# A change to a kernel

A Trainium2 kernel in raw Bass. Each change is traced through the code before it is run; then its result is given, and at the end why.

## The inputs

From the reference program:

~~~python
kernel_name = 'mk_metaformer_d1_conv_nchw384_r4_fc019b'
~~~

The reference program's inputs, by name, type and shape:

~~~text
x: float32 [1, 96, 48, 48]
L0_conv_w_qkv: float32 [288, 96]
L0_conv_b_qkv: float32 [288]
L0_conv_w_dw: float32 [288, 1, 3, 3]
L0_conv_b_dw: float32 [288]
L0_conv_w_proj: float32 [96, 96]
L0_conv_b_proj: float32 [96]
L0_conv_temperature: float32 [8, 1, 1]
L0_conv_a1: float32 [1]
L0_conv_a2: float32 [1]
L0_conv_a3: float32 [1]
L0_conv_a4: float32 [1]
L0_ffn_gate_w: float32 [96, 4]
L0_ffn_gate_b: float32 [4]
L0_ffn_w1: float32 [4, 96, 384]
L0_ffn_b1: float32 [4, 384]
L0_ffn_w2: float32 [4, 384, 96]
L0_ffn_b2: float32 [4, 96]
~~~

## The kernel

This version passes the check below. Parts that the changes do not touch are left out, as marked.

~~~python
import concourse.bass as bass
from concourse import mybir
from contextlib import ExitStack
F32 = mybir.dt.float32
F32R = mybir.dt.float32r
BF16 = mybir.dt.bfloat16
I32 = mybir.dt.int32
ALU = mybir.AluOpType
ACT = mybir.ActivationFunctionType
AX = mybir.AxisListType
C = 96
IMG = 48
TOK = IMG * IMG
POOL = IMG // 2
PIX = POOL * POOL
PAD = POOL + 2
HEADS = 8
DH = C // HEADS
KEEP = (DH // 2, DH * 2 // 3, DH * 3 // 4, DH * 4 // 5)
E = 4
HID = 4 * C
HT = HID // 128
NH = E * HT
CH = 384
NCH = TOK // CH
TPC = CH // 128
NT = TOK // 128
# ... lines 28 to 33 stand in the diff
HP = PIX // 2
P_QKV = 0
P_PROJ = P_QKV + 3 * C
P_GATE = P_PROJ + C
P_DW = P_GATE + E
P_BDW = P_DW + 27
P_BPROJ = P_BDW + 3
P_TEMP = P_BPROJ + 1
P_A = P_TEMP + 1
# ... lines 43 to 57 stand in the diff
            return ctx.enter_context(nc.sbuf_tensor(name, shape, dt))
        def sem(name):
            return ctx.enter_context(nc.semaphore(name))
        psum = ctx.enter_context(nc.psum_tensor("psum", [128, 8 * BANK], F32))
        def bank(b, rows=C, cols=BANK, at=0):
            return psum[0:rows, b * BANK + at:b * BANK + at + cols]
        xs = sb("xs", [C, TOK])
# ... lines 65 to 82 stand in the diff
        var = sb("var", [128, NT])
# ... lines 84 to 91 stand in the diff
        vc = sb("vc", [C, PIX])
        diag = sb("diag", [C, 9 * C])
        sqj = sb("sqj", [C, PIX])
        ssq = sb("ssq", [C, 2])
        n2 = sb("n2", [C, 2])
        n2h = sb("n2h", [C, 2])
        n2t = sb("n2t", [C, 2])
# ... lines 99 to 106 left out
        equal = sb("equal", [C, DH * DH])
        rank = sb("rank", [C, DH])
        kept = sb("kept", [C, 4 * DH])
        ksum = sb("ksum", [C, 4])
        coef = sb("coef", [C, 4])
        att = sb("att", [C, DH])
        att_blk = sb("att_blk", [C, C])
# ... lines 114 to 124 stand in the diff
        gateT = sb("gateT", [128, TOK], BF16)
        gb = sb("gb", [C, 2 * CH])
        hf = sb("hf", [128, 2 * 2 * CH])
# ... lines 128 to 137 stand in the diff
        w_split = sem("w_split")
        dve_chain = sem("dve_chain")
# ... lines 140 to 149 stand in the diff
        nmax_done, exp_done = sem("nmax_done"), sem("exp_done")
        att_ready, attT_done, attT_copied = sem("att_ready"), sem("attT_done"), sem("attT_copied")
# ... lines 152 to 159 stand in the diff
        out_done = sem("out_done")
        block = ctx.enter_context(nc.Block())
        def padded(g):
            return pooled[:, g * PAD * PAD:(g + 1) * PAD * PAD].rearrange("p (a b) -> p a b", b=PAD)
        def tap(g, t, r0=0, rows=POOL):
            dy, dx = divmod(t, 3)
            return padded(g)[:, r0 + dy:r0 + dy + rows, dx:dx + POOL]
        def grid(ap):
            return ap.rearrange("p (a b) -> p a b", b=POOL)
        def cols(ap, c, n=CH):
# ... lines 170 to 179 stand in the diff
                sp.wait_ge(acc_done, c * E + E)
                sp.dma_start(out[:, bass.ds(c * CH, CH)], cols(xs, c)).then_inc(out_done, 16)
            sp.wait_ge(out_done, 16 * NCH)
        @block.gpsimd
        def _(pool):
            chain = [0]
            def link(ins):
# ... lines 187 to 249 stand in the diff
                act.wait_ge(av_done, b + 1)
                act.activation(go[:, b * HP:(b + 1) * HP], bank(6 + b, cols=HP), ACT.Gelu).then_inc(gelu_o, 1)
            for b in range(2):
# ... lines 253 to 267 stand in the diff
                        act.activation(cols(gb, e % 2), bank(6 + e % 2, cols=CH), ACT.Copy).then_inc(gb_copied, 1)
            def chunk(c, first=False):
                for p in range(NPAIR):
                    act.wait_ge(l1_done, c * NPAIR + p + 1)
                    if not (first and p < 2):
                        act.wait_ge(h_split, 2 * (c * NPAIR + p - 1))
                    act.activation(cols(hf, p % 2, 2 * CH).rearrange("p (j n) -> p j n", n=CH),
# ... lines 275 to 282 stand in the diff
                                           psum[0:3 * E, (6 + b % 2) * BANK:(6 + b % 2) * BANK + 384].bitcast(BF16),
                                           ACT.Copy).then_inc(gT_copied, 1)
                    if p >= LAG:
                        gates(c, p - LAG)
                    elif not first:
                        gates(c - 1, p - LAG + NPAIR)
            chunk(0, True)
            with act.Fori(1, NCH) as c:
                chunk(c)
            for q in range(NPAIR - LAG, NPAIR):
                gates(NCH - 1, q)
        @block.vector
        def _(dve):
            chain = [0]
            def link(ins):
                chain[0] += 1
                ins.then_inc(dve_chain, 1)
                dve.wait_ge(dve_chain, chain[0])
            def rsqrt(y, v, nh, t):
                link(dve.tensor_scalar(y.bitcast(I32), v.bitcast(I32), -0.5, 1597463007.0, ALU.mult, ALU.add))
                link(dve.tensor_scalar(nh, v, -0.5, None, ALU.mult))
                for _ in range(3):
# ... lines 305 to 331 stand in the diff
                        "p (a y b x) -> p a b y x", y=2, b=POOL, x=2)
# ... lines 333 to 350 stand in the diff
            dve.tensor_tensor(rqt[:, :], rnorm[:, 0:1], pars[0:C, P_TEMP:P_TEMP + 1], ALU.mult).then_inc(rnorm_done, 1)
            dve.wait_ge(rnorm_done, 1)
            dve.wait_ge(rk_spread, 1)
            link(dve.tensor_tensor(rk_blk[:, :], bank(1, cols=C), cst[0:C, K_BLK:K_BLK + C], ALU.mult))
            dve.wait_ge(score_done, 1)
            link(dve.scalar_tensor_tensor(sc_blk[:, :], bank(0, cols=C), rqt[:, 0:1], rk_blk[:, :], ALU.mult, ALU.mult))
            link(dve.tensor_reduce(sc[:, :], sc_blk[:, :].rearrange("p (h d) -> p d h", d=DH), AX.X, ALU.add))
            dve.tensor_reduce(nmax[:, :], sc[:, :], AX.X, ALU.max, negate=True).then_inc(nmax_done, 1)
            other = sc[:, :].unsqueeze(1).broadcast_to([C, DH, DH])
            own = sc[:, :].unsqueeze(2).broadcast_to([C, DH, DH])
            sq3 = lambda t: t[:, :].rearrange("p (i j) -> p i j", j=DH)
            dve.tensor_tensor(sq3(above), other, own, ALU.is_gt)
            link(dve.tensor_tensor(sq3(equal), other, own, ALU.is_equal))
            link(dve.tensor_tensor(equal[:, :], equal[:, :], cst[0:C, K_TRI:K_TRI + DH * DH], ALU.mult))
            link(dve.tensor_tensor(above[:, :], above[:, :], equal[:, :], ALU.add))
            link(dve.tensor_reduce(rank[:, :], sq3(above), AX.X, ALU.add))
            dve.wait_ge(exp_done, 1)
            for i, k in enumerate(KEEP):
                ins = dve.scalar_tensor_tensor(kept[:, i * DH:(i + 1) * DH], rank[:, :], float(k), ex[:, :],
                                               ALU.is_lt, ALU.mult, accum_out=ksum[:, i:i + 1])
            link(ins)
            link(dve.reciprocal(coef[:, :], ksum[:, :]))
            link(dve.tensor_tensor(coef[:, :], coef[:, :], pars[0:C, P_A:P_A + 4], ALU.mult))
            link(dve.tensor_scalar(att[:, :], kept[:, 0:DH], coef[:, 0:1], None, ALU.mult))
            for i in range(1, 4):
                link(dve.scalar_tensor_tensor(att[:, :], kept[:, i * DH:(i + 1) * DH], coef[:, i:i + 1], att[:, :],
                                              ALU.mult, ALU.add))
            dve.tensor_tensor(att_blk[:, :].rearrange("p (h d) -> p h d", d=DH),
                              att[:, :].unsqueeze(1).broadcast_to([C, HEADS, DH]),
                              cst[0:C, K_BLK:K_BLK + C].rearrange("p (h d) -> p h d", d=DH),
                              ALU.mult).then_inc(att_ready, 1)
            dve.wait_ge(attT_done, 1)
            dve.tensor_copy(attT[:, :], bank(4, cols=C)).then_inc(attT_copied, 1)
            for b in range(2):
                dve.wait_ge(proj_ready, b + 1)
                xv = xs[:, b * TOK // 2:(b + 1) * TOK // 2].rearrange("p (a y b x) -> p y a b x", y=2, b=POOL, x=2)
# ... lines 387 to 399 stand in the diff
                link(dve.reciprocal(gm[:, :], gm[:, :]))
                link(dve.tensor_tensor(g3(gs), g3(ge), per_e(gm), ALU.mult))
# ... lines 402 to 413 stand in the diff
                link(dve.tensor_scalar(gm[:, :], gm[:, :], 1e-9, None, ALU.add))
                link(dve.reciprocal(gm[:, :], gm[:, :]))
                link(dve.tensor_tensor(g3(gate), g3(gate), per_e(gm), ALU.mult))
                part = gparts[:, :].rearrange("p (t k e) -> p t k e", k=3, e=E)
                link(dve.tensor_copy(part[:, :, 0], g3(gate)))
                link(dve.tensor_tensor(g3(gs), g3(gate), part[:, :, 0], ALU.subtract))
                link(dve.tensor_copy(part[:, :, 1], g3(gs)))
                dve.tensor_tensor(part[:, :, 2], g3(gs), part[:, :, 1], ALU.subtract).then_inc(gparts_done, 1)
            def outputs(c, q):
                for e in range(E):
                    if last_pair(e) == q:
# ... lines 425 to 428 left out
                        dve.scalar_tensor_tensor(cols(yg, e % 2), bank(4 + e % 2, cols=CH),
                                                 pars[0:C, P_B2 + e:P_B2 + e + 1], cols(gb, e % 2),
                                                 ALU.add, ALU.mult).then_inc(y_gated, 1)
            def chunk(c, first=False):
                for p in range(NPAIR):
                    n = c * NPAIR + p
                    dve.wait_ge(gelu_done, n + 1)
                    if not (first and p < HB):
                        dve.wait_ge(l2_done, 2 * (n - HB + 1))
                    h = cols(hf, p % 2, 2 * CH)
                    hi, lo = cols(h_hi, p % HB, 2 * CH), cols(h_lo, p % HB, 2 * CH)
# ... lines 440 to 446 stand in the diff
                    elif not first:
                        outputs(c - 1, p - LAG + NPAIR)
            chunk(0, True)
            with dve.Fori(1, NCH) as c:
                chunk(c)
            for q in range(NPAIR - LAG, NPAIR):
# ... lines 453 to 502 stand in the diff
                    if n >= 4:
                        pe.wait_ge(pool_done, n - 3)
# ... lines 505 to 525 stand in the diff
                                start=(j == 0), stop=(j == TB - 1))
            ins.then_inc(score_done, 1)
            pe.wait_ge(rnorm_done, 1)
            pe.matmul(bank(1, cols=C), rnorm[:, 1:2].broadcast_to([C, C]), ident[0:C, 0:C],
                      start=True, stop=True).then_inc(rk_spread, 1)
# ... lines 531 to 537 stand in the diff
            for b in range(2):
# ... lines 539 to 552 stand in the diff
                    w = slice(j * 128, (j + 1) * 128)
                    pe.matmul(o, w1_hi[:, w], cols(xn_hi, c), start=True, stop=False)
                    pe.matmul(o, w1_hi[:, w], cols(xn_lo, c), start=False, stop=False)
                    ins = pe.matmul(o, w1_lo[:, w], cols(xn_hi, c), start=False, stop=True)
# ... lines 557 to 563 stand in the diff
                                  start=True, stop=True).then_inc(gb_done, 1)
                pe.wait_ge(h_split, 2 * (c * NPAIR + q + 1))
                for j in (2 * q, 2 * q + 1):
                    e, t = divmod(j, HT)
                    if t == 0 and not (isinstance(c, int) and c == 0 and e < 2):
                        pe.wait_ge(y_gated, c * E + e - 1)
                    o = bank(4 + e % 2, cols=CH)
                    w = slice(j * C, (j + 1) * C)
                    at = (q % HB) * 2 * CH + (j % 2) * CH
                    pe.matmul(o, w2_hi[:, w], h_hi[:, at:at + CH], start=(t == 0), stop=False)
                    pe.matmul(o, w2_hi[:, w], h_lo[:, at:at + CH], start=False, stop=False)
                    ins = pe.matmul(o, w2_lo[:, w], h_hi[:, at:at + CH], start=False, stop=(t == HT - 1))
                    ins.then_inc(l2_done, 1)
            def chunk(c, first=False):
                for p in range(NPAIR):
# ... lines 579 to 585 stand in the diff
                                pe.wait_ge(gT_copied, 1)
                            dst = psum[0:3 * E, (6 + b % 2) * BANK:(6 + b % 2) * BANK + 384].bitcast(BF16)
                            for t in range(6):
                                k = b * 6 + t
# ... lines 590 to 602 stand in the diff
                chunk(c)
            for q in range(NPAIR - LAG, NPAIR):
                second_product(NCH - 1, q)
def _constants():
# ... lines 607 to 617 stand in the diff
           L0_ffn_gate_w, L0_ffn_gate_b, L0_ffn_w1, L0_ffn_b1, L0_ffn_w2, L0_ffn_b2):
    import numpy as np
    import concourse.bacc as bacc
    from concourse import mybir as mb
    from concourse.bass_utils import run_bass_kernel_spmd as run
    f = lambda a: np.ascontiguousarray(np.asarray(a))
    par = np.zeros((C + 1, P_END), np.float32)
    par[:C, P_QKV:P_QKV + 3 * C] = f(L0_conv_w_qkv).T
    par[C, P_QKV:P_QKV + 3 * C] = f(L0_conv_b_qkv)
    par[:C, P_PROJ:P_PROJ + C] = f(L0_conv_w_proj).T
    par[:C, P_GATE:P_GATE + E] = f(L0_ffn_gate_w)
    par[C, P_GATE:P_GATE + E] = f(L0_ffn_gate_b)
    par[:C, P_DW:P_DW + 27] = f(L0_conv_w_dw).reshape(3, C, 9).transpose(1, 0, 2).reshape(C, 27)
    par[:C, P_BDW:P_BDW + 3] = f(L0_conv_b_dw).reshape(3, C).T
    par[:C, P_BPROJ] = f(L0_conv_b_proj)
    par[:C, P_TEMP] = np.repeat(f(L0_conv_temperature).reshape(-1), DH)
    for i, a in enumerate((L0_conv_a1, L0_conv_a2, L0_conv_a3, L0_conv_a4)):
        par[:C, P_A + i] = f(a)[0]
# ... lines 636 to 646 stand in the diff
    out = nc.dram_tensor("out", (C, TOK), mb.dt.float32, kind="ExternalOutput").ap()
    build(nc, *args, out)
    r = run(nc, [arrays], core_ids=[0])
    return r.results[0]["out"].reshape(1, C, IMG, IMG)
~~~

## The check

Each version is built for the chip and then run in the instruction-level simulator with its race detector on. The run must end, and the outputs must be finite and agree with the reference within bounds. A version can fail by a data race, a semaphore race, a deadlock, NaN or inf, wrong values, a read of memory that it has not written, or a refusal by the build. The simulator fills memory that was never written with NaN and refuses most reads of bytes that still belong to an earlier tile. The race detector takes semaphore waits and drains, with what follows from them, as order. Queue order serves between TensorE's matmuls and transposes, except in the row-tile case below; on another engine it does not order a compute instruction's write after an earlier compute instruction's read, whatever the distance. It also counts as data races, when nothing orders them, two engines on one PSUM bank and 32-partition quadrant, reads included; two matmuls from different row tiles of one tiling mode into one bank and quadrant; and two Pool instructions in which different Q7 cores both read or both write the same 16 partitions, the cores being counted from each operand's start partition. A wait on an engine's compute instruction covers its earlier compute instructions. Most reads of SBUF or PSUM bytes last written under another tensor's name are refused, padding included.

## Change 1, to the kernel above

~~~diff
--- before.py
+++ after.py
@@ -28,6 +28,7 @@
 HALF = NCH // 2
 NPAIR = NH // 2
 LAG = 2
+GATE_STEP = 2
 HB = 3
 BANK = 512
 TB = PIX // C
@@ -43,15 +44,13 @@
 P_B2 = P_A + 4
 P_END = P_B2 + E
 K_ID = 0
-K_CEN = K_ID + 128
-K_BLK = K_CEN + C
+K_BLK = K_ID + 128
 K_TRI = K_BLK + C
 K_TRIE = K_TRI + DH * DH
-K_SEL = K_TRIE + E * E
-K_END = K_SEL + E * C
+K_END = K_TRIE + E * E
 def last_pair(e):
     return (HT * e + HT - 1) // 2
-def build(nc, x, par, b1, w1, w2, const, out):
+def build(nc, x, xt, par, b1, w1, w2, const, sel, out):
     ctx = ExitStack()
     with ctx:
         def sb(name, shape, dt=F32):
@@ -65,18 +64,20 @@
         pars = sb("pars", [C + 1, P_END])
         cst = sb("cst", [128, K_END])
         ident = cst[:, K_ID:K_ID + 128]
-        ident_r = sb("ident_r", [128, 128], F32R)
         ident_b = sb("ident_b", [128, 128], BF16)
         sel_b = sb("sel_b", [128, E * C], BF16)
-        mean_w = sb("mean_w", [C, 1])
+        sels = sb("sels", [3 * E, E * C])
+        gate_r = sb("gate_r", [C + 1, 2 * E], F32R)
         w1s = sb("w1s", [C + 1, E * HID])
         w1_hi = sb("w1_hi", [C + 1, E * HID], F32R)
         w1_lo = sb("w1_lo", [C + 1, E * HID], F32R)
         w2s = sb("w2s", [128, NH * C])
         w2_hi = sb("w2_hi", [128, NH * C], F32R)
         w2_lo = sb("w2_lo", [128, NH * C], F32R)
-        xc = sb("xc", [C, TOK])
-        sq = sb("sq", [C, TOK])
+        xT = sb("xT", [128, NT * C])
+        xnT = sb("xnT", [128, NT * C])
+        stats = sb("stats", [128, NT * 6])
+        mv = sb("mv", [128, NT * 2])
         xn = sb("xn", [C + 1, TOK])
         xn_hi = sb("xn_hi", [C + 1, TOK], F32R)
         xn_lo = sb("xn_lo", [C + 1, TOK], F32R)
@@ -84,8 +85,6 @@
         seed = sb("seed", [128, NT])
         nhalf = sb("nhalf", [128, NT])
         newton = sb("newton", [128, NT])
-        rs_hi = sb("rs_hi", [128, NT], F32R)
-        rs_lo = sb("rs_lo", [128, NT], F32R)
         pooled = sb("pooled", [C, 3 * PAD * PAD])
         qkc = sb("qkc", [C, 2 * PIX])
         qkT = sb("qkT", [C, 2 * PIX])
@@ -114,11 +113,12 @@
         attT = sb("attT", [C, C])
         go = sb("go", [C, PIX])
         pr = sb("pr", [C, PIX])
+        g8 = sb("g8", [128, NT * 2 * E])
+        vprod = sb("vprod", [C, 2 * PIX])
         gs = sb("gs", [128, NT * E])
         gm = sb("gm", [128, NT])
         ge = sb("ge", [128, NT * E])
         gcmp = sb("gcmp", [128, NT * E * E])
-        geq = sb("geq", [128, NT * E * E])
         grank = sb("grank", [128, NT * E])
         gate = sb("gate", [128, NT * E])
         gparts = sb("gparts", [128, NT * 3 * E], BF16)
@@ -128,10 +128,13 @@
         h_hi = sb("h_hi", [128, HB * 2 * CH], F32R)
         h_lo = sb("h_lo", [128, HB * 2 * CH], F32R)
         yg = sb("yg", [C, 2 * CH])
-        x_in = [sem(f"x_in{i}") for i in range(3)]
+        x_in = sem("x_in")
+        xt_in = [sem(f"xt_in{i}") for i in range(2)]
+        sel_in = sem("sel_in")
         par_in, cst_in, w1_in, w2_in = sem("par_in"), sem("cst_in"), sem("w1_in"), sem("w2_in")
         ones_set = sem("ones_set")
         rows_set = sem("rows_set")
+        lastrow_set = sem("lastrow_set")
         ident_set = sem("ident_set")
         diag_set = sem("diag_set")
         sel_set = sem("sel_set")
@@ -140,10 +143,13 @@
         act_chain = sem("act_chain")
         pool_chain = sem("pool_chain")
         ln = [{n: sem(f"ln{i}_{n}") for n in
-               ("centred", "xc", "sq", "var", "rstd", "spread", "xn")} for i in range(2)]
+               ("stats", "normed", "turned", "xn")} for i in range(2)]
+        x2T_done = sem("x2T_done")
+        gate_split = sem("gate_split")
         qkv_done, pool_done = sem("qkv_done"), sem("pool_done")
-        conv_done = sem("conv_done")
-        vconv_done, v_ready = sem("vconv_done"), sem("v_ready")
+        kconv_done, k_ready = sem("kconv_done"), sem("k_ready")
+        qtap_done, qconv_done = sem("qtap_done"), sem("qconv_done")
+        vprod_done, v_ready = sem("vprod_done"), sem("v_ready")
         ssq_done, rnorm_done = sem("ssq_done"), sem("rnorm_done")
         qkT_done, qkT_copied = sem("qkT_done"), sem("qkT_copied")
         rk_spread, score_done = sem("rk_spread"), sem("score_done")
@@ -152,8 +158,8 @@
         av_done, gelu_o, proj_done, proj_ready = sem("av_done"), sem("gelu_o"), sem("proj_done"), sem("proj_ready")
         x2_ready = sem("x2_ready")
         split_hi, split_lo = sem("split_hi"), sem("split_lo")
-        gscore_done, gsub_done, gexp_done, gparts_done = (
-            sem("gscore_done"), sem("gsub_done"), sem("gexp_done"), sem("gparts_done"))
+        gscore_done, gscore_copied, gsub_done, gexp_done, gparts_done = (
+            sem("gscore_done"), sem("gscore_copied"), sem("gsub_done"), sem("gexp_done"), sem("gparts_done"))
         gT_done, gT_copied = sem("gT_done"), sem("gT_copied")
         l1_done, gelu_done, h_split, l2_done = sem("l1_done"), sem("gelu_done"), sem("h_split"), sem("l2_done")
         gb_done, gb_copied, y_gated, acc_done = sem("gb_done"), sem("gb_copied"), sem("y_gated"), sem("acc_done")
@@ -170,10 +176,12 @@
             return ap[:, bass.ds(c * n, n)]
         @block.sync
         def _(sp):
-            third = TOK // 3
-            sp.dma_start(xs[:, 0:third], x[:, 0:third]).then_inc(x_in[0], 16)
+            hw = NT // 2 * C
+            sp.dma_start(xT[:, 0:hw], xt[:, 0:hw]).then_inc(xt_in[0], 16)
             sp.dma_start(pars[:, :], par).then_inc(par_in, 16)
-            sp.dma_start(xs[:, 2 * third:], x[:, 2 * third:]).then_inc(x_in[2], 16)
+            sp.dma_start(w1s[0:C, :].rearrange("p (e h) -> p e h", e=E),
+                         w1.rearrange("e d h -> d e h")).then_inc(w1_in, 16)
+            sp.dma_start(w1s[C:C + 1, :], b1).then_inc(w1_in, 16)
             sp.dma_start(w2s[:, :].rearrange("p (j d) -> p j d", d=C),
                          w2.rearrange("e (t p) d -> p (e t) d", p=128)).then_inc(w2_in, 16)
             with sp.Fori(0, NCH) as c:
@@ -187,63 +195,89 @@
                 chain[0] += 1
                 ins.then_inc(pool_chain, 1)
                 pool.wait_ge(pool_chain, chain[0])
-            pool.memset(mean_w[:, :], 1.0 / C).then_inc(ones_set, 1)
             pool.memset(pooled[:, :], 0.0).then_inc(ones_set, 1)
             pool.memset(gateT[:, :].bitcast(F32), 0.0).then_inc(ones_set, 1)
             pool.wait_ge(par_in, 16)
             pool.wait_ge(cst_in, 16)
             for t in range(9):
                 pool.tensor_scalar(diag[:, t * C:(t + 1) * C], ident[0:C, 0:C],
-                                   pars[0:C, P_DW + 18 + t:P_DW + 19 + t], None, ALU.mult).then_inc(diag_set, 1)
-            pool.tensor_copy(sel_b[:, :], cst[:, K_SEL:K_SEL + E * C]).then_inc(sel_set, 1)
+                                   pars[0:C, P_DW + 9 + t:P_DW + 10 + t], None, ALU.mult).then_inc(diag_set, 1)
+            pool.memset(sel_b[:, :].bitcast(F32), 0.0).then_inc(sel_set, 1)
+            pool.wait_ge(sel_set, 1)
+            pool.wait_ge(sel_in, 16)
+            pool.tensor_copy(sel_b[0:3 * E, :], sels[:, :]).then_inc(sel_set, 1)
+            pool.wait_ge(sel_set, 2)
+            pool.wait_ge(gate_split, 1)
+            pool.tensor_tensor(gate_r[:, E:2 * E], pars[:, P_GATE:P_GATE + E], gate_r[:, 0:E].bitcast(F32),
+                               ALU.subtract).then_inc(gate_split, 1)
+            pool.wait_ge(gate_split, 2)
+            pool.memset(xn_hi[C:C + 1, :].bitcast(F32), 1.0).then_inc(lastrow_set, 1)
+            pool.memset(xn_lo[C:C + 1, :].bitcast(F32), 0.0).then_inc(lastrow_set, 1)
+            pool.wait_ge(lastrow_set, 2)
+            for t in range(1, 9):
+                pool.wait_ge(vprod_done, t + 1)
+                if t >= 2:
+                    pool.wait_ge(v_ready, t - 1)
+                pool.tensor_tensor(vc[:, :], vc[:, :], vprod[:, (t % 2) * PIX:(t % 2 + 1) * PIX],
+                                   ALU.add).then_inc(v_ready, 1)
+            pool.wait_ge(v_ready, 8)
             pool.wait_ge(w_split, 2)
             pool.tensor_tensor(w1_lo[:, :], w1s[:, :], w1_hi[:, :].bitcast(F32), ALU.subtract).then_inc(w_split, 1)
             pool.tensor_tensor(w2_lo[:, :], w2s[:, :], w2_hi[:, :].bitcast(F32), ALU.subtract).then_inc(w_split, 1)
-            for c in range(NCH):
-                pool.wait_ge(split_hi, c + 1)
-                pool.tensor_tensor(cols(xn_lo, c)[0:C], cols(xn, c)[0:C], cols(xn_hi, c)[0:C].bitcast(F32),
-                                   ALU.subtract).then_inc(split_lo, 1)
+            pool.wait_ge(w_split, 4)
             for c in range(NCH):
                 for e in range(E):
                     pool.wait_ge(y_gated, c * E + e + 1)
                     if e:
                         pool.wait_ge(acc_done, c * E + e)
                     pool.tensor_tensor(cols(xs, c), cols(xs, c), cols(yg, e % 2), ALU.add).then_inc(acc_done, 1)
-        def ln_scalar(act, i, ready):
-            s = ln[i]
-            for c in range(NCH):
-                act.wait_ge(s["centred"], c + 1)
-                act.activation(cols(xc, c), bank(ready[c % 2], cols=CH), ACT.Copy).then_inc(s["xc"], 1)
-                act.activation(cols(sq, c), bank(ready[c % 2], cols=CH), ACT.Square).then_inc(s["sq"], 1)
         @block.scalar
         def _(act):
-            third = TOK // 3
+            hw = NT // 2 * C
             act.dma_start(cst[:, :], const).then_inc(cst_in, 16)
-            act.dma_start(xs[:, third:2 * third], x[:, third:2 * third]).then_inc(x_in[1], 16)
-            act.dma_start(w1s[0:C, :].rearrange("p (e h) -> p e h", e=E),
-                          w1.rearrange("e d h -> d e h")).then_inc(w1_in, 16)
-            act.dma_start(w1s[C:C + 1, :], b1).then_inc(w1_in, 16)
+            act.dma_start(xT[:, hw:], xt[:, hw:]).then_inc(xt_in[1], 16)
+            act.dma_start(sels[:, :], sel).then_inc(sel_in, 16)
+            act.dma_start(xs[:, :], x).then_inc(x_in, 16)
             act.wait_ge(cst_in, 16)
-            act.activation(ident_r[:, :], ident, ACT.Copy).then_inc(ident_set, 1)
             act.activation(ident_b[:, :], ident, ACT.Copy).then_inc(ident_set, 1)
-            ln_scalar(act, 0, (0, 1))
-            act.wait_ge(w1_in, 32)
-            act.activation(w1_hi[:, :], w1s[:, :], ACT.Copy).then_inc(w_split, 1)
-            act.wait_ge(w2_in, 16)
-            act.activation(w2_hi[:, :], w2s[:, :], ACT.Copy).then_inc(w_split, 1)
-            for n, g in enumerate((1, 0)):
-                act.wait_ge(conv_done, n + 1)
-                act.activation(sqj[:, :], qkc[:, g * PIX:(g + 1) * PIX], ACT.Square,
-                               accum_out=ssq[:, g:g + 1]).then_inc(ssq_done, 1)
-                act.wait_ge(ssq_done, n + 1)
-                for b in range(2):
-                    act.wait_ge(qkT_done, 2 * n + b + 1)
-                    act.activation(qkT[:, g * PIX + b * HP:g * PIX + (b + 1) * HP],
-                                   bank(4 + 2 * g + b, cols=HP), ACT.Copy).then_inc(qkT_copied, 1)
-            for b in range(2):
-                act.wait_ge(vconv_done, b + 1)
-                act.activation(vc[:, b * HP:(b + 1) * HP], bank(2 + b, cols=HP), ACT.Identity,
-                               bias=pars[0:C, P_BDW + 2:P_BDW + 3]).then_inc(v_ready, 1)
+            act.wait_ge(par_in, 16)
+            act.activation(gate_r[:, 0:E], pars[:, P_GATE:P_GATE + E], ACT.Copy).then_inc(gate_split, 1)
+            for c in range(NCH):
+                act.wait_ge(ln[0]["turned"], c + 1)
+                act.activation(cols(xn, c)[0:C], bank(4 + c % 2, cols=CH), ACT.Copy).then_inc(ln[0]["xn"], 1)
+            act.wait_ge(pool_done, 6)
+            for t in range(9):
+                w = pars[0:C, P_DW + 18 + t:P_DW + 19 + t]
+                if t == 0:
+                    act.activation(grid(vc[:, :]), tap(2, t), ACT.Identity, scale=w,
+                                   bias=pars[0:C, P_BDW + 2:P_BDW + 3]).then_inc(vprod_done, 1)
+                else:
+                    if t >= 3:
+                        act.wait_ge(v_ready, t - 2)
+                    act.activation(grid(vprod[:, (t % 2) * PIX:(t % 2 + 1) * PIX]), tap(2, t), ACT.Copy,
+                                   scale=w).then_inc(vprod_done, 1)
+                if t == 2:
+                    act.wait_ge(w1_in, 32)
+                    act.activation(w1_hi[:, :], w1s[:, :], ACT.Copy).then_inc(w_split, 1)
+                if t == 4:
+                    act.wait_ge(w2_in, 16)
+                    act.activation(w2_hi[:, :], w2s[:, :], ACT.Copy).then_inc(w_split, 1)
+            for b in range(2):
+                act.wait_ge(kconv_done, b + 1)
+                act.activation(qkc[:, PIX + b * HP:PIX + (b + 1) * HP], bank(2 + b, cols=HP), ACT.Identity,
+                               bias=pars[0:C, P_BDW + 1:P_BDW + 2]).then_inc(k_ready, 1)
+            act.wait_ge(k_ready, 2)
+            act.activation(sqj[:, :], qkc[:, PIX:], ACT.Square, accum_out=ssq[:, 1:2]).then_inc(ssq_done, 1)
+            for b in range(2):
+                act.wait_ge(qkT_done, b + 1)
+                act.activation(qkT[:, PIX + b * HP:PIX + (b + 1) * HP], bank(6 + b, cols=HP),
+                               ACT.Copy).then_inc(qkT_copied, 1)
+            act.wait_ge(qconv_done, 2)
+            act.wait_ge(ssq_done, 1)
+            act.activation(sqj[:, :], qkc[:, 0:PIX], ACT.Square, accum_out=ssq[:, 0:1]).then_inc(ssq_done, 1)
+            for b in range(2):
+                act.wait_ge(qkT_done, b + 3)
+                act.activation(qkT[:, b * HP:(b + 1) * HP], bank(4 + b, cols=HP), ACT.Copy).then_inc(qkT_copied, 1)
             act.wait_ge(nmax_done, 1)
             act.activation(ex[:, :], sc[:, :], ACT.Exp, bias=nmax[:, 0:1]).then_inc(exp_done, 1)
             for b in range(2):
@@ -253,15 +287,16 @@
                 act.wait_ge(proj_done, b + 1)
                 act.activation(pr[:, b * HP:(b + 1) * HP], bank(b, cols=HP), ACT.Identity,
                                bias=pars[0:C, P_BPROJ:P_BPROJ + 1]).then_inc(proj_ready, 1)
-            ln_scalar(act, 1, (4, 5))
             for c in range(NCH):
-                act.wait_ge(ln[1]["xn"], c + 1)
-                act.activation(cols(xn_hi, c), cols(xn, c), ACT.Copy).then_inc(split_hi, 1)
+                act.wait_ge(ln[1]["turned"], c + 1)
+                act.activation(cols(xn_hi, c)[0:C], bank(c % 2, cols=CH), ACT.Copy).then_inc(split_hi, 1)
+            act.wait_ge(gscore_done, 1)
+            act.activation(g8[:, :], bank(4, 128, NT * 2 * E), ACT.Copy).then_inc(gscore_copied, 1)
             act.wait_ge(gsub_done, 1)
             act.activation(ge[:, :], gs[:, :], ACT.Exp).then_inc(gexp_done, 1)
             def gates(c, q):
                 for e in range(E):
-                    if last_pair(e) - 1 == q:
+                    if last_pair(e) == q:
                         act.wait_ge(gb_done, c * E + e + 1)
                         if not (isinstance(c, int) and c == 0 and e < 2):
                             act.wait_ge(y_gated, c * E + e - 1)
@@ -275,8 +310,8 @@
                                    psum[:, (p % 2) * 2 * BANK:(p % 2 + 1) * 2 * BANK]
                                    .rearrange("p (j n) -> p j n", n=BANK)[:, :, 0:CH],
                                    ACT.Gelu).then_inc(gelu_done, 1)
-                    if first and p == 0:
-                        act.wait_ge(ones_set, 3)
+                    if first and p == GATE_STEP:
+                        act.wait_ge(ones_set, 2)
                         for b in range(3):
                             act.wait_ge(gT_done, b + 1)
                             act.activation(gateT[0:3 * E, b * 768:(b + 1) * 768],
@@ -305,27 +340,31 @@
                     link(dve.tensor_tensor(t, y, y, ALU.mult))
                     link(dve.tensor_tensor(t, t, nh, ALU.mult))
                     link(dve.scalar_tensor_tensor(y, t, 1.5, y, ALU.add, ALU.mult))
-            def ln_vector(i, eps, spread_banks):
-                s = ln[i]
+            def ln_vector(i, eps, src, ready):
                 for half in range(2):
-                    w = HALF * TPC
-                    z = slice(half * w, (half + 1) * w)
-                    dve.wait_ge(s["var"], half + 1)
-                    link(dve.tensor_scalar(var[:, z], bank(2 + half, 128, w), eps, None, ALU.add))
+                    tiles = range(half * NT // 2, (half + 1) * NT // 2)
+                    z = slice(half * NT // 2, (half + 1) * NT // 2)
+                    for k in tiles:
+                        ready(k)
+                        ins = dve.bn_stats(stats[:, k * 6:(k + 1) * 6], src(k))
+                    link(ins)
+                    for k in tiles:
+                        ins = dve.bn_aggr(mv[:, 2 * k:2 * k + 2], stats[:, k * 6:(k + 1) * 6])
+                    link(ins)
+                    link(dve.tensor_scalar(var[:, z], mv[:, :].rearrange("p (t k) -> p t k", k=2)[:, z, 1], eps,
+                                           None, ALU.add))
                     rsqrt(seed[:, z], var[:, z], nhalf[:, z], newton[:, z])
-                    link(dve.tensor_copy(rs_hi[:, z], seed[:, z]))
-                    dve.tensor_tensor(rs_lo[:, z], seed[:, z], rs_hi[:, z].bitcast(F32),
-                                      ALU.subtract).then_inc(s["rstd"], 1)
-                    for c in range(half * HALF, (half + 1) * HALF):
-                        dve.wait_ge(s["spread"], c + 1)
-                        dve.wait_ge(s["xc"], c + 1)
-                        dve.tensor_tensor(cols(xn, c)[0:C], bank(spread_banks[c % 2], cols=CH), cols(xc, c),
-                                          ALU.mult).then_inc(s["xn"], 1)
+                    for k in tiles:
+                        dve.tensor_scalar(xnT[:, k * C:(k + 1) * C], src(k), mv[:, 2 * k:2 * k + 1],
+                                          seed[:, k:k + 1], ALU.subtract, ALU.mult).then_inc(ln[i]["normed"], 1)
+            def x_arrives(k):
+                if k % (NT // 2) == 0:
+                    dve.wait_ge(xt_in[k // (NT // 2)], 16)
             dve.memset(xn[C:C + 1, :], 1.0).then_inc(rows_set, 1)
-            dve.memset(xn_lo[C:C + 1, :].bitcast(F32), 0.0).then_inc(rows_set, 1)
-            ln_vector(0, 1e-6, (4, 5))
+            ln_vector(0, 1e-6, lambda k: xT[:, k * C:(k + 1) * C], x_arrives)
             n = 0
-            for g in (1, 0, 2):
+            dve.wait_ge(ones_set, 1)
+            for g in (2, 1, 0):
                 for c in range(NCH):
                     dve.wait_ge(qkv_done, n + 1)
                     src = bank((6, 7, 0, 1)[n % 4], cols=CH).rearrange(
@@ -333,18 +372,18 @@
                     dve.tensor_reduce(padded(g)[:, 1 + 4 * c:5 + 4 * c, 1:1 + POOL], src, AX.XY,
                                       ALU.max).then_inc(pool_done, 1)
                     n += 1
-            for n, g in enumerate((1, 0)):
-                dve.wait_ge(pool_done, 6 * (n + 1))
-                o = grid(qkc[:, g * PIX:(g + 1) * PIX])
-                link(dve.tensor_scalar(o, tap(g, 0), pars[0:C, P_DW + 9 * g:P_DW + 9 * g + 1],
-                                       pars[0:C, P_BDW + g:P_BDW + g + 1], ALU.mult, ALU.add))
-                for t in range(1, 9):
-                    ins = dve.scalar_tensor_tensor(o, tap(g, t), pars[0:C, P_DW + 9 * g + t:P_DW + 9 * g + t + 1],
-                                                   o, ALU.mult, ALU.add)
-                    if t < 8:
-                        link(ins)
+            dve.wait_ge(pool_done, 18)
+            for t in range(9):
+                w = pars[0:C, P_DW + t:P_DW + t + 1]
+                for b in range(2):
+                    o = grid(qkc[:, b * HP:(b + 1) * HP])
+                    i = tap(0, t, b * POOL // 2, POOL // 2)
+                    if t == 0:
+                        ins = dve.tensor_scalar(o, i, w, pars[0:C, P_BDW:P_BDW + 1], ALU.mult, ALU.add)
                     else:
-                        ins.then_inc(conv_done, 1)
+                        dve.wait_ge(qtap_done, 2 * (t - 1) + b + 1)
+                        ins = dve.scalar_tensor_tensor(o, i, w, o, ALU.mult, ALU.add)
+                    ins.then_inc(qtap_done if t < 8 else qconv_done, 1)
             dve.wait_ge(ssq_done, 2)
             link(dve.tensor_scalar(n2[:, :], ssq[:, :], 1e-24, None, ALU.max))
             rsqrt(rnorm[:, :], n2[:, :], n2h[:, :], n2t[:, :])
@@ -387,13 +426,21 @@
                 pv = grid(pr[:, b * HP:(b + 1) * HP]).unsqueeze(3).broadcast_to([C, POOL // 2, POOL, 2])
                 for y in range(2):
                     dve.tensor_tensor(xv[:, y], xv[:, y], pv, ALU.add).then_inc(x2_ready, 1)
-            ln_vector(1, 1e-5, (6, 7))
+            def x2_arrives(k):
+                if k % TPC == 0:
+                    dve.wait_ge(x2T_done, k // TPC + 1)
+            ln_vector(1, 1e-5, lambda k: bank(2 + k // TPC, 128, C, at=k % TPC * C), x2_arrives)
+            for c in range(NCH):
+                dve.wait_ge(split_hi, c + 1)
+                dve.tensor_tensor(cols(xn_lo, c)[0:C], bank(c % 2, cols=CH), cols(xn_hi, c)[0:C].bitcast(F32),
+                                  ALU.subtract).then_inc(split_lo, 1)
             g3 = lambda t: t[:, :].rearrange("p (t e) -> p t e", e=E)
             per_e = lambda t: t[:, :].unsqueeze(2).broadcast_to([128, NT, E])
-            dve.wait_ge(gscore_done, 1)
-            link(dve.tensor_reduce(gm[:, :], bank(4, 128, NT * E).rearrange("p (t e) -> p t e", e=E), AX.X, ALU.max))
-            dve.tensor_tensor(g3(gs), bank(4, 128, NT * E).rearrange("p (t e) -> p t e", e=E), per_e(gm),
-                              ALU.subtract).then_inc(gsub_done, 1)
+            g8v = g8[:, :].rearrange("p (t k e) -> p t k e", k=2, e=E)
+            dve.wait_ge(gscore_copied, 1)
+            link(dve.tensor_tensor(g3(gs), g8v[:, :, 0], g8v[:, :, 1], ALU.add))
+            link(dve.tensor_reduce(gm[:, :], g3(gs), AX.X, ALU.max))
+            dve.tensor_tensor(g3(gs), g3(gs), per_e(gm), ALU.subtract).then_inc(gsub_done, 1)
             def gate_steps():
                 dve.wait_ge(gexp_done, 1)
                 link(dve.tensor_reduce(gm[:, :], g3(ge), AX.X, ALU.add))
@@ -402,12 +449,11 @@
                 g4 = lambda t: t[:, :].rearrange("p (t i j) -> p t i j", i=E, j=E)
                 gother = g3(gs).unsqueeze(2).broadcast_to([128, NT, E, E])
                 gown = g3(gs).unsqueeze(3).broadcast_to([128, NT, E, E])
-                tri = cst[:, K_TRIE:K_TRIE + E * E].unsqueeze(1).broadcast_to([128, NT, E * E])
-                dve.tensor_tensor(g4(gcmp), gother, gown, ALU.is_gt)
-                link(dve.tensor_tensor(g4(geq), gother, gown, ALU.is_equal))
-                g16 = lambda t: t[:, :].rearrange("p (t i) -> p t i", i=E * E)
-                link(dve.tensor_tensor(g16(geq), g16(geq), tri, ALU.mult))
-                link(dve.tensor_tensor(gcmp[:, :], gcmp[:, :], geq[:, :], ALU.add))
+                link(dve.tensor_tensor(g4(gcmp), gother, gown, ALU.is_gt))
+                for i in range(1, E):
+                    ins = dve.tensor_tensor(g4(gcmp)[:, :, i, 0:i], gother[:, :, i, 0:i], gown[:, :, i, 0:i],
+                                            ALU.is_ge)
+                link(ins)
                 link(dve.tensor_reduce(grank[:, :], g4(gcmp), AX.X, ALU.add))
                 link(dve.scalar_tensor_tensor(gate[:, :], grank[:, :], 2.0, gs[:, :], ALU.is_lt, ALU.mult))
                 link(dve.tensor_reduce(gm[:, :], g3(gate), AX.X, ALU.add))
@@ -440,7 +486,7 @@
                     dve.tensor_copy(hi, h).then_inc(h_split, 1)
                     dve.wait_ge(h_split, 2 * n + 1)
                     dve.tensor_tensor(lo, h, hi.bitcast(F32), ALU.subtract).then_inc(h_split, 1)
-                    if first and p == 0:
+                    if first and p == 1:
                         gate_steps()
                     if p >= LAG:
                         outputs(c, p - LAG)
@@ -453,50 +499,21 @@
                 outputs(NCH - 1, q)
         @block.tensor
         def _(pe):
-            def ln_tensor(i, src_ready, centre_banks, spread_banks):
-                s = ln[i]
-                def spread(c):
+            def turn_back(i, banks, read):
+                for c in range(NCH):
                     if c >= 2:
-                        pe.wait_ge(s["xn"], c - 1)
+                        pe.wait_ge(read, c - 1)
                     for t in range(TPC):
                         k = c * TPC + t
-                        o = bank(spread_banks[c % 2], cols=128, at=t * 128)
-                        pe.matmul(o, rs_hi[:, k:k + 1].broadcast_to([128, C]), ident_r[:, :], start=(t == 0), stop=False, skip_group_check=True)
-                        ins = pe.matmul(o, rs_lo[:, k:k + 1].broadcast_to([128, C]), ident_r[:, :], start=False, stop=True, skip_group_check=True)
-                    ins.then_inc(s["spread"], 1)
-                def stats(c):
-                    pe.wait_ge(s["sq"], c + 1)
-                    for t in range(TPC):
-                        k = c * TPC + t
-                        ins = pe.matmul(bank(2 + c // HALF, 128, 1, at=k % (HALF * TPC)),
-                                        sq[:, k * 128:(k + 1) * 128], mean_w[:, :], start=True, stop=True)
-                    if c % HALF == HALF - 1:
-                        ins.then_inc(s["var"], 1)
-                for c in range(NCH):
-                    src_ready(c)
-                    if c >= 2:
-                        pe.wait_ge(s["sq"], c - 1)
-                    pe.matmul(bank(centre_banks[c % 2], cols=CH), cst[0:C, K_CEN:K_CEN + C], cols(xs, c),
-                              start=True, stop=True).then_inc(s["centred"], 1)
-                    if c >= 1:
-                        stats(c - 1)
-                    if c == HALF + 1:
-                        pe.wait_ge(s["rstd"], 1)
-                        for cc in range(2):
-                            spread(cc)
-                stats(NCH - 1)
-                spread(2)
-                pe.wait_ge(s["rstd"], 2)
-                for c in range(HALF, NCH):
-                    spread(c)
+                        pe.wait_ge(ln[i]["normed"], k + 1)
+                        ins = pe.transpose(bank(banks[c % 2], cols=128, at=t * 128), xnT[:, k * C:(k + 1) * C], ident)
+                    ins.then_inc(ln[i]["turned"], 1)
             pe.wait_ge(cst_in, 16)
+            turn_back(0, (4, 5), ln[0]["xn"])
             pe.wait_ge(par_in, 16)
-            pe.wait_ge(ones_set, 3)
-            pe.wait_ge(rows_set, 2)
-            pe.wait_ge(ident_set, 2)
-            ln_tensor(0, lambda c: pe.wait_ge(x_in[c // 2], 16), (0, 1), (4, 5))
+            pe.wait_ge(rows_set, 1)
             n = 0
-            for g in (1, 0, 2):
+            for g in (2, 1, 0):
                 for c in range(NCH):
                     if n < NCH:
                         pe.wait_ge(ln[0]["xn"], c + 1)
@@ -505,21 +522,25 @@
                     pe.matmul(bank((6, 7, 0, 1)[n % 4], cols=CH), pars[:, P_QKV + g * C:P_QKV + (g + 1) * C],
                               cols(xn, c), start=True, stop=True).then_inc(qkv_done, 1)
                     n += 1
-            pe.wait_ge(pool_done, 18)
+            pe.wait_ge(pool_done, 12)
             pe.wait_ge(diag_set, 9)
             for b in range(2):
                 for t in range(9):
                     ins = pe.matmul(bank(2 + b, cols=HP), diag[:, t * C:(t + 1) * C],
-                                    tap(2, t, b * POOL // 2, POOL // 2), start=(t == 0), stop=(t == 8))
-                ins.then_inc(vconv_done, 1)
-            for n, g in enumerate((1, 0)):
-                pe.wait_ge(conv_done, n + 1)
-                for b in range(2):
-                    for t in range(TB // 2):
-                        j = b * (TB // 2) + t
-                        ins = pe.transpose(bank(4 + 2 * g + b, cols=C, at=t * C),
-                                           qkc[:, g * PIX + j * C:g * PIX + (j + 1) * C], ident[0:C, 0:C])
-                    ins.then_inc(qkT_done, 1)
+                                    tap(1, t, b * POOL // 2, POOL // 2), start=(t == 0), stop=(t == 8))
+                ins.then_inc(kconv_done, 1)
+            def turn(g, b):
+                for t in range(TB // 2):
+                    at = g * PIX + b * HP + t * C
+                    ins = pe.transpose(bank(4 + 2 * g + b, cols=C, at=t * C), qkc[:, at:at + C], ident[0:C, 0:C])
+                ins.then_inc(qkT_done, 1)
+            pe.wait_ge(pool_done, 18)
+            for b in range(2):
+                pe.wait_ge(k_ready, b + 1)
+                turn(1, b)
+            for b in range(2):
+                pe.wait_ge(qconv_done, b + 1)
+                turn(0, b)
             pe.wait_ge(qkT_copied, 4)
             for j in range(TB):
                 ins = pe.matmul(bank(0, cols=C), qkT[:, j * C:(j + 1) * C], qkT[:, PIX + j * C:PIX + (j + 1) * C],
@@ -531,7 +552,7 @@
             pe.wait_ge(att_ready, 1)
             pe.transpose(bank(4, cols=C), att_blk[:, :], ident[0:C, 0:C]).then_inc(attT_done, 1)
             pe.wait_ge(attT_copied, 1)
-            pe.wait_ge(v_ready, 2)
+            pe.wait_ge(v_ready, 8)
             for b in range(2):
                 pe.matmul(bank(6 + b, cols=HP), attT[:, :], vc[:, b * HP:(b + 1) * HP],
                           start=True, stop=True).then_inc(av_done, 1)
@@ -539,14 +560,24 @@
                 pe.wait_ge(gelu_o, b + 1)
                 pe.matmul(bank(b, cols=HP), pars[0:C, P_PROJ:P_PROJ + C], go[:, b * HP:(b + 1) * HP],
                           start=True, stop=True).then_inc(proj_done, 1)
-            ln_tensor(1, lambda c: pe.wait_ge(x2_ready, 2 * (c // HALF + 1)), (4, 5), (6, 7))
-            pe.wait_ge(ln[1]["xn"], NCH)
+            for c in range(NCH):
+                pe.wait_ge(x2_ready, 2 * (c // HALF + 1))
+                for t in range(TPC):
+                    k = c * TPC + t
+                    ins = pe.transpose(bank(2 + c, 128, C, at=t * C), xs[:, k * 128:(k + 1) * 128], ident[0:C, 0:C])
+                ins.then_inc(x2T_done, 1)
+            turn_back(1, (0, 1), split_lo)
+            pe.wait_ge(split_lo, NCH)
+            pe.wait_ge(lastrow_set, 2)
+            pe.wait_ge(gate_split, 2)
             for k in range(NT):
-                ins = pe.matmul(bank(4, 128, E, at=k * E), xn[:, k * 128:(k + 1) * 128],
-                                pars[:, P_GATE:P_GATE + E], start=True, stop=True)
+                w = slice(k * 128, (k + 1) * 128)
+                pe.matmul(bank(4, 128, 2 * E, at=k * 2 * E), xn_hi[:, w], gate_r[:, :], start=True, stop=False,
+                          skip_group_check=True)
+                ins = pe.matmul(bank(4, 128, E, at=k * 2 * E), xn_lo[:, w], gate_r[:, 0:E], start=False, stop=True,
+                                skip_group_check=True)
             ins.then_inc(gscore_done, 1)
             pe.wait_ge(w_split, 4)
-            pe.wait_ge(split_lo, NCH)
             def first_product(c, p):
                 for j in (2 * p, 2 * p + 1):
                     o = bank(2 * (p % 2) + j % 2, 128, CH)
@@ -557,7 +588,7 @@
                 ins.then_inc(l1_done, 1)
             def second_product(c, q):
                 for e in range(E):
-                    if last_pair(e) - 1 == q:
+                    if last_pair(e) == q:
                         if not (isinstance(c, int) and c == 0 and e < 2):
                             pe.wait_ge(gb_copied, c * E + e - 1)
                         pe.matmul(bank(6 + e % 2, cols=CH), sel_b[:, e * C:(e + 1) * C], cols(gateT, c),
@@ -579,7 +610,11 @@
                     if not (first and p < 2):
                         pe.wait_ge(gelu_done, c * NPAIR + p - 1)
                     first_product(c, p)
-                    if first and p == 0:
+                    if p >= LAG:
+                        second_product(c, p - LAG)
+                    elif not first:
+                        second_product(c - 1, p - LAG + NPAIR)
+                    if first and p == GATE_STEP:
                         pe.wait_ge(gparts_done, 1)
                         for b in range(3):
                             if b == 2:
@@ -590,13 +625,8 @@
                                 ins = pe.transpose(dst[:, t * 128:(t + 1) * 128],
                                                    gparts[:, k * 3 * E:(k + 1) * 3 * E], ident_b[:, :])
                             ins.then_inc(gT_done, 1)
-                    if first and p == LAG:
                         pe.wait_ge(gT_copied, 3)
-                    if p >= LAG:
-                        second_product(c, p - LAG)
-                    elif not first:
-                        second_product(c - 1, p - LAG + NPAIR)
-            pe.wait_ge(sel_set, 1)
+            pe.wait_ge(sel_set, 2)
             pe.wait_ge(gsub_done, 1)
             chunk(0, True)
             with pe.Fori(1, NCH) as c:
@@ -607,11 +637,9 @@
     import numpy as np
     k = np.zeros((128, K_END), np.float32)
     k[:, K_ID:K_ID + 128] = np.eye(128)
-    k[:C, K_CEN:K_CEN + C] = np.eye(C) - 1.0 / C
     k[:C, K_BLK:K_BLK + C] = np.kron(np.eye(HEADS), np.ones((DH, DH)))
     k[:, K_TRI:K_TRI + DH * DH] = np.tril(np.ones((DH, DH)), -1).reshape(-1)
     k[:, K_TRIE:K_TRIE + E * E] = np.tril(np.ones((E, E)), -1).reshape(-1)
-    k[:3 * E, K_SEL:K_SEL + E * C] = np.tile(np.repeat(np.eye(E), C, axis=1), (3, 1))
     return k
 def kernel(x, L0_conv_w_qkv, L0_conv_b_qkv, L0_conv_w_dw, L0_conv_b_dw, L0_conv_w_proj, L0_conv_b_proj,
            L0_conv_temperature, L0_conv_a1, L0_conv_a2, L0_conv_a3, L0_conv_a4,
@@ -636,11 +664,13 @@
     par[:C, P_B2:P_B2 + E] = f(L0_ffn_b2).T
     arrays = {
         "x": f(x).reshape(C, TOK),
+        "xt": f(f(x).reshape(C, NT, 128).transpose(2, 1, 0)).reshape(128, NT * C),
         "par": par,
         "b1": f(L0_ffn_b1).reshape(1, E * HID),
         "w1": f(L0_ffn_w1),
         "w2": f(L0_ffn_w2),
         "consts": _constants(),
+        "sel": np.tile(np.repeat(np.eye(E, dtype=np.float32), C, axis=1), (3, 1)),
     }
     nc = bacc.Bacc("TRN2", target_bir_lowering=False, num_devices=1)
     args = [nc.dram_tensor(n, a.shape, mb.dt.float32, kind="ExternalInput").ap() for n, a in arrays.items()]
~~~

### Trace

1. Hunks, in order.
- Constants: `GATE_STEP = 2`; `K_CEN` and `K_SEL` go; `build` gains `xt` and `sel`.
- Buffers: `ident_r`, `mean_w`, `xc`, `sq`, `rs_hi`, `rs_lo` and `geq` go. `sels`, `gate_r`, `xT`, `xnT`, `stats`, `mv`, `g8` and `vprod` come.
- Semaphores: `x_in` becomes one semaphore; `xt_in[2]`, `sel_in`, `lastrow_set`, `gate_split`, `k_ready`, `qtap_done`, `vprod_done`, `x2T_done` and others are new.
- sync: loads `xT` half 0, `pars`, w1, w2.
- gpsimd: `diag` for K, `sel_b`, `gate_r` low part, last rows of `xn_hi`/`xn_lo`, V accumulation.
- scalar: loads `cst`, `xT` half 1, `sels`, `xs`; copies `xn`, V products, K bias, `split_hi`, `g8`.
- vector: bn_stats layer norm, Q convolution, `split_lo`, gating ranks.
- tensor: `turn_back`, K convolution, `x2T` in banks 2 to 7, f32r gate product, gates moved to p = 2.
- Host: `xt`, `sel` arrays.

2. Space. Per partition the removals are 512 + 4 + 9216 + 9216 + 144 + 1152 and 1920 from `cst`, about 22164 bytes. Additions are 1536 + 32 + 6912 + 6912 + 432 + 144 + 576 + 4608, about 21152. The total shrinks.

3. First layer norm. DVE waits `xt_in[0]` at k = 0 and `xt_in[1]` at k = 9, both to 16, so `xT` is ordered after its DMAs. Nine bn_stats, then `link(ins)` on the last covers the earlier ones. `normed` rises once per tile. PE tile k waits `normed >= k + 1`: 1 at first, 18 at the end. Is bank 4 rewritten under the ACT copy? At c = 2 PE waits `xn >= 1`, at c = 5 `xn >= 4`; the copy from the same bank two chunks before is complete. Only C of `xn`'s rows are written here; row 96 comes from `rows_set`, awaited by PE.

4. V path. ACT writes `vc` at t = 0, then `vprod` slot t % 2. Pool at t = 1 waits `vprod_done >= 2`; at t = 8 it waits 9 and `v_ready >= 7`. ACT at t = 3 reuses slot 1 after `v_ready >= 1`, which is Pool's t = 1 add. At t = 8 it needs 6, the add of t = 6 in the same slot 0. Each reuse is covered. `pool_done >= 6` covers g = 2, now the first group pooled, and DVE waited `ones_set >= 1` for the `pooled` memset.

5. K and Q. K taps come after `pool_done >= 12` and `diag_set >= 9`, into banks 2 and 3, unused until then. `turn(1, b)` uses banks 6 and 7 after `pool_done >= 18`. `turn(0, b)` uses 4 and 5, whose last ACT reads are covered by `ln[0]["xn"]` through 6. In Q, step t of half b waits `qtap_done >= 2*(t-1)+b+1`; t = 1, b = 0 needs 1 and t = 8, b = 1 needs 16, each being the previous write of that half.

6. Removed waits. The old `ln_tensor(0, ...)` carried `pe.wait_ge(x_in[c // 2], 16)`. That was the wait on the arrival of `xs`. The first norm now reads `xT`, so does any other instruction wait for `xs`? The load is `act.dma_start(xs[:, :], x).then_inc(x_in, 16)`. The waits on loads in the new text are `xt_in` (DVE), `cst_in` and `par_in`, `sel_in` (Pool), `w1_in` and `w2_in` (ACT). No line printed has a wait on `x_in`.

7. First reader of `xs`: DVE, b = 0, after `dve.wait_ge(proj_ready, b + 1)`, does `dve.tensor_tensor(xv[:, y], xv[:, y], pv, ALU.add)`, with `xv` a view of `xs[:, 0:1152]`. This reads and overwrites bytes the DMA writes. Does `proj_ready` reach the DMA indirectly? It goes back through `proj_done`, `gelu_o`, `av_done`, `attT_copied`, `exp_done`, the convolutions, `ln[0]` and then `xt_in`, `par_in`, `cst_in`; `v_ready` leads to the taps. None is incremented by the `xs` DMA.

8. Does queue position help? The `xs` load is the last of four on the ACT queue. Even a completed wait for `sels`, issued before it, says nothing of it. The Trainium skill's DMA page says completion is not FIFO per issuing engine, and that the ordering an author has is the completion semaphore reaching its full increment. The left-out ranges are buffer declarations before `equal` and four lines inside `outputs`. `outputs` is first called in the feed-forward loop, long after these adds on the same DVE stream, so a wait there could not order them. The load and the add are therefore unordered, in both the write-to-read and write-to-write sense. In simulated time the load probably lands far earlier, so the values and NaN checks would not be what trips.

9. Second norm. PE transposes `xs` into bank 2 + c after `x2_ready >= 2` for c < 3 and 4 after. DVE reads bank 2 + k // 3 after `x2T_done`. Earlier users of banks 2 to 7 are covered by `k_ready`, `attT_copied`, `qkT_copied` and `gelu_o`. Does PE waiting `split_lo >= 1` at c = 2 deadlock with DVE, which starts `split_lo` only after both halves? Both halves need only `x2T_done`, issued earlier by PE, so it proceeds. ACT and DVE read bank c % 2 in turn, through `split_hi`.

10. Gates. The row-96 writes are awaited by `lastrow_set >= 2`, and `gate_r` by `gate_split >= 2`. Bank 4 takes 18 × 8 = 144 columns, read by ACT after `gscore_done`; the later `gsub_done` wait holds PE's reuse. `last_pair` is 1, 2, 4, 5, so `second_product(0, 0)` at p = 2 has no gate broadcast and banks 6 and 7 are free for the gate transposes; ACT copies after its p = 2 gelu, and DVE made `gparts` at p = 1. No cycle forms. The `gcmp` overwrites follow a linked comparison and touch disjoint columns.

11. Weighing. The buffer, PSUM and semaphore chains examined hold; the one open place is the residual add on `xs` against its own load. It needs no unlucky schedule for a detector that, between a DMA and a DVE instruction, counts only semaphores and drains: nothing links the two on any schedule. The forecast is a data race on `xs`, between the ACT-queue DMA and the DVE `xv` add.

Verdict before the run: it fails with a data race (chance of passing: 4 in 100).

### Result

The version failed with a data race.

~~~text
RaceCondition: Single-core race (core 0)
READ(xs) without proper synchronization with prior op WRITE(xs) that updates x_in to 16, but this READ only waited on x_in >= 0. The prior op is SDMA packets on HWDGE queue of Activation (qActDynamicHW) engines 0,1,2,3,4,5,6,7,8,9,10,11,12,13,14,15 (#3 on engine 0).
Prior Instruction I-202 : ACT DMACopy out=[dt.float32@xs_set:[[2304, 96], [1, 2304]]] in=[dt.float32@x_set:[[2304, 96], [1, 2304]]] queue=qActDynamicHW mode=Copy oob_is_err=True cce_op=AluOpType.bypass single_packet=False ant_dge_precooked=True  update:S[x_in]+=16
Current Instruction I-650 : DVE TensorTensor wait:S[proj_ready]>=1 out=[dt.float32@xs_set:[[2304, 96], [96, 12], [1, 48]]] in=[dt.float32@xs_set:[[2304, 96], [96, 12], [1, 48]], dt.float32@pr_set:[[576, 96], [1, 288], [0, 2]]] op=AluOpType.add  update:S[x2_ready]++1
~~~

## Trying a fix

Steps 6 to 8 found it: I-202, the ACT-queue load that raises `x_in` to 16, is unordered before I-650, the DVE add that waits only for `proj_ready` >= 1. DVE must wait for `x_in` >= 16 before the loop, since every later use of `xs` follows those adds.

~~~diff
--- before.py
+++ after.py
@@ -421,4 +421,5 @@
             dve.wait_ge(attT_done, 1)
             dve.tensor_copy(attT[:, :], bank(4, cols=C)).then_inc(attT_copied, 1)
+            dve.wait_ge(x_in, 16)
             for b in range(2):
                 dve.wait_ge(proj_ready, b + 1)
~~~

One load raises `x_in`, so the count of 16 means that all of `xs` has landed. PE's transposes follow through `x2_ready`, Pool's adds through `y_gated` and the stores through `acc_done`. The ACT queue issues the load before any of its waits, so no deadlock arises. The remaining risk is a fault after I-650 that the first one hid, in the second norm or the gates; their waits, recounted, appear complete. Chance of passing: 91 in 100.

The patched version passed the check.

The run confirms that one wait on `x_in` closes the race and that no further fault stops the check; the patched version was not run on a chip. The patch cures the fault: no residual add can read or overwrite `xs` before the load ends. It gives up no part of the change, only the forbidden overlap. A TensorE wait on `x_in` before the projection matmuls would also reach DVE, through `proj_done` and `proj_ready`, so the wait need not stand on DVE itself, as the "must" before the patch says; that placement was not run.

## Why change 1 failed

The rule comes from the DMA page of the Trainium skill: the order that an author has over a DMA is its completion semaphore at the full increment. Before the change, TensorE's wait inside `ln_tensor(0, ...)` held until each third of `xs` had landed, and the residual adds came behind it through the norm and convolution chain. That protection left with the old reader.

On a chip the hazard is real, since a late load could give stale operands or overwrite sums. Whether the load would ever be that late was not run.

The trace in hindsight. Step 6 decided it by asking which wait left with `ln_tensor(0, ...)`. Step 7 named the add that the run stopped at, and its finding that no semaphore behind `proj_ready` comes from the load holds.

Recounted and right: 22164 bytes removed against 21152 added, `qtap_done` 16 for the last tap, `v_ready` 6 at t = 8, `last_pair` 1, 2, 4, 5, and 144 columns in bank 4.

Step 8 met the left-out lines and bounded them soundly by stream order. Its remark that the load "probably lands far earlier" is a guess that no run shows.

The patched version adds one wait only, so for the simulator it settles the doubts closed in steps 3 to 5, 9 and 10. No second fault showed.

To carry over. When a change redirects an early stage to a second copy of the input, list the waits deleted with the old reader. Then check that every remaining access to the original buffer is ordered, by its own wait or by one earlier in its chain, after that load's completion semaphore at its full count.
